# LayerNorm bank and token placement for the second feed-forward block, an earlier first-slab build in the projection tail, and filler matmuls with reordered statistics in the cold start

A Trainium2 kernel in raw Bass for eight cores, reviewed for correctness before it was run.

## The reference

~~~python
import numpy as np
import jax
import jax.numpy as jnp
def _softmax(x, axis=-1):
    return jax.nn.softmax(x, axis=axis)
def _gelu(x):
    return jax.nn.gelu(x, approximate=True)
def _silu(x):
    return jax.nn.silu(x)
def _sigmoid(x):
    return jax.nn.sigmoid(x)
def _layernorm(x, axis=-1, eps=1e-5):
    m = jnp.mean(x, axis=axis, keepdims=True)
    v = jnp.var(x, axis=axis, keepdims=True)
    return (x - m) / jnp.sqrt(v + eps)
def _scatter_add(tgt, idx, src, axis=0):
    return tgt.at[idx].add(src)
def _segment_sum(src, seg, n):
    return jax.ops.segment_sum(src, seg, n)
kernel_name = 'mk_macaron_d1_jaxref_1024_1448ea'
def setup_inputs(seed: int = 0):
    np.random.seed(seed)
    _w = jnp.asarray
    def _L0_attn_setup():
        import jax, jax.numpy as jnp
        import numpy as np
        DIM = 1024
        DIM_HEAD = 128
        HEADS = 8
        DIM_INNER = DIM_HEAD * HEADS
        key = jax.random.key(seed)
        k_x, k_qkv, k_out = jax.random.split(key, 3)
        x = jax.random.normal(k_x, (2, 2048, DIM), dtype=jnp.float32)
        gamma = jnp.ones((DIM,), dtype=jnp.float32)
        w_qkv = jax.random.uniform(k_qkv, (DIM_INNER * 3, DIM), dtype=jnp.float32, minval=-1.0, maxval=1.0) / np.sqrt(DIM)
        w_out = jax.random.uniform(k_out, (DIM, DIM_INNER), dtype=jnp.float32, minval=-1.0, maxval=1.0) / np.sqrt(DIM_INNER)
        return {'x': x, 'gamma': gamma, 'w_qkv': w_qkv, 'w_out': w_out}
    _L0_attn_in = _L0_attn_setup()
    def _L0_ffn_setup():
        import jax, jax.numpy as jnp
        import numpy as np
        LORA_DIM = 16
        LORA_TOKEN_INDEX = 1
        B, S, D, H = (4, 2048, 1024, 4096)
        key = jax.random.key(seed)
        ks = jax.random.split(key, 6)
        x = jax.random.normal(ks[0], (B, S, D), dtype=jnp.float32)
        W1 = jax.random.normal(ks[1], (H, D), dtype=jnp.float32) * 0.02
        b1 = jnp.zeros((H,), dtype=jnp.float32)
        W2 = jax.random.normal(ks[2], (D, H), dtype=jnp.float32) * 0.02
        b2 = jnp.zeros((D,), dtype=jnp.float32)
        scale = jnp.asarray(0.001, dtype=jnp.float32)
        return {'x': x, 'W1': W1, 'b1': b1, 'W2': W2, 'b2': b2, 'scale': scale}
    _L0_ffn_in = _L0_ffn_setup()
    _d = {
        "L0_attn_x": _L0_attn_in["x"],
        "L0_attn_gamma": _L0_attn_in["gamma"],
        "L0_attn_w_qkv": _L0_attn_in["w_qkv"],
        "L0_attn_w_out": _L0_attn_in["w_out"],
        "L0_ffn_W1": _L0_ffn_in["W1"],
        "L0_ffn_b1": _L0_ffn_in["b1"],
        "L0_ffn_W2": _L0_ffn_in["W2"],
        "L0_ffn_b2": _L0_ffn_in["b2"],
        "L0_ffn_scale": _L0_ffn_in["scale"],
    }
    _x0 = _d["L0_attn_x"]
    _d["L0_attn_x"] = jax.random.normal(jax.random.fold_in(jax.random.key(seed), 1), (16, 2048, 1024), dtype=_x0.dtype)
    del _x0
    return _d
def reference(L0_attn_x, L0_attn_gamma, L0_attn_w_qkv, L0_attn_w_out, L0_ffn_W1, L0_ffn_b1, L0_ffn_W2, L0_ffn_b2, L0_ffn_scale):
    def _L0_attn_ref(x, gamma, w_qkv, w_out):
        import jax, jax.numpy as jnp
        import numpy as np
        DIM = 1024
        DIM_HEAD = 128
        HEADS = 8
        DIM_INNER = DIM_HEAD * HEADS
        scale_norm = DIM ** 0.5
        scale_attn = DIM_HEAD ** (-0.5)
        l2 = jnp.sqrt(jnp.sum(x * x, axis=-1, keepdims=True))
        xn = x / jnp.maximum(l2, 1e-12) * scale_norm * gamma
        qkv = jnp.einsum('bnc,fc->bnf', xn, w_qkv)
        b, n, _ = qkv.shape
        qkv = qkv.reshape(b, n, 3, HEADS, DIM_HEAD)
        q, k, v = (qkv[:, :, 0], qkv[:, :, 1], qkv[:, :, 2])
        q = q * scale_attn
        sim = jnp.einsum('bihd,bjhd->bhij', q, k)
        causal_mask = jnp.triu(jnp.ones((n, n), dtype=bool), k=1)
        neg = -jnp.finfo(sim.dtype).max
        sim = jnp.where(causal_mask, neg, sim)
        attn = jax.nn.softmax(sim, axis=-1)
        out = jnp.einsum('bhij,bjhd->bihd', attn, v)
        out = out.reshape(b, n, DIM_INNER)
        return jnp.einsum('bnf,cf->bnc', out, w_out)
    def _L0_ffn_ref(x, W1, b1, W2, b2, scale):
        import jax, jax.numpy as jnp
        import numpy as np
        LORA_DIM = 16
        LORA_TOKEN_INDEX = 1
        B, S, D, H = (4, 2048, 1024, 4096)
        Bx, Sx, Dx = x.shape
        Hx = W1.shape[0]
        lt = jax.lax.dynamic_slice_in_dim(x, LORA_TOKEN_INDEX, LORA_DIM, axis=1)
        even = lt[:, ::2, :]
        odd = lt[:, 1::2, :]
        m1 = (even[:, :4, :, None] * odd[:, :4, None, :]).reshape(Bx, Hx, Dx)
        m2 = (even[:, 4:, :, None] * odd[:, 4:, None, :]).reshape(Bx, Dx, Hx)
        h = jnp.einsum('bsd,hd->bsh', x, W1) + scale * jnp.einsum('bsd,bhd->bsh', x, m1) + b1
        h = jax.nn.gelu(h, approximate=False)
        out = jnp.einsum('bsh,oh->bso', h, W2) + scale * jnp.einsum('bsh,boh->bso', h, m2) + b2
        return out
    x = L0_attn_x
    x = x + 0.5 * _L0_ffn_ref(_layernorm(x, axis=-1), L0_ffn_W1, L0_ffn_b1, L0_ffn_W2, L0_ffn_b2, L0_ffn_scale)
    x = x + _L0_attn_ref(_layernorm(x, axis=-1), L0_attn_gamma, L0_attn_w_qkv, L0_attn_w_out)
    x = x + 0.5 * _L0_ffn_ref(_layernorm(x, axis=-1), L0_ffn_W1, L0_ffn_b1, L0_ffn_W2, L0_ffn_b2, L0_ffn_scale)
    return x
~~~

## The kernel before

This version passed the check below.

Parts that the change does not touch are left out, as marked.

~~~python
import contextlib
import numpy as np
import ml_dtypes
import concourse.bass as bass
import concourse.mybir as mybir
F32 = mybir.dt.float32
BF16 = mybir.dt.bfloat16
AF = mybir.ActivationFunctionType
ALU = mybir.AluOpType
AX = mybir.AxisListType
bfnp = ml_dtypes.bfloat16
DM = 1024
S = 2048
BPC = 2
H = 4096
CC = 8
HC = 32
DH = 128
HEADS = 8
NHALF = 2
HPH = 4
SCALE_ATTN = DH ** -0.5
CUSH = 30.0
NT = 1024
LN_EPS = 1e-5
QO0, K0, V0 = 0, 5 * S, 8 * S
NSLAB = 24
SLABW = 4096
# ... lines 29 to 50 left out
COMPUTE_SIGS = (
# ... lines 52 to 56 left out
DMA_SIGS = ("ini", "late", "xp0", "xp1", "xp2", "xp3", "xr0", "xr1", "xr2", "xr3", "evw", "evq", "ev0", "ev1", "xs2", "fl0", "fl1", "wc0", "wc1", "wc2", "last") + tuple(
# ... lines 58 to 64 left out
def chunk_steps(st, seq, ti, q, nh):
# ... lines 66 to 69 left out
    return [(0, 8)]
def cold(st, seq, n0):
    return st == "f1" and seq == 0 and n0 < NT
def applied_by_pool(st, seq, n0, cc):
# ... lines 74 to 96 left out
USES = weight_uses()
USE_NO = {name: n for n, (name, _) in enumerate(USES)}
FEED = [n for n, (name, _) in enumerate(USES) if name[0] != "at"]
AHEAD = 3
UNITS = [(h, qb) for h in range(HEADS) for qb in range(4)]
# ... lines 102 to 107 left out
FIRST = [("v", 0, t) for t in range(8)]
# ... lines 109 to 111 left out
LATER = [("q", 1, 3), ("k", 1, 3)]
# ... lines 113 to 119 left out
HALVES = [(6, 6, 6, 6)] + [(6, 4, 5, 5)] * 5 + [(6, 5, 5, 2), (3, 3, 8, 8)]
TAIL = [(qb, oc) for oc in range(CC) for qb in (1, 2)] + [(3, oc) for oc in range(CC)]
# ... lines 122 to 209 left out
SCHED = attn_order()
S_BANK = (0, 1, 2)
SUM_OF = {i[4]: (i[5], i[3] // 4) for i in SCHED if i[0] == "pv"}
LAST_G = {i[5]: i[4] for i in SCHED if i[0] == "pv"}
LAST_OF = {}
# ... lines 215 to 217 left out
LAST_PROJ = [i[1:4] for i in SCHED if i[0] == "proj"][-1]
def emit(tables):
    nc = bass.Bass("TRN2", target_bir_lowering=False)
    C = host_constants()
    xT = nc.dram_tensor("xT", [BPC, CC, 128, S], F32, kind="ExternalInput").ap()
    outT = nc.dram_tensor("outT", [BPC, CC, 128, S], F32, kind="ExternalOutput").ap()
    wall = nc.dram_tensor("wall", [NSLAB, 128, SLABW], F32, kind="ExternalInput").ap()
    smallh = nc.dram_tensor("smallh", [128, SM_W], F32, kind="ExternalInput").ap()
    evd = nc.dram_tensor("evd", [2, 2, 16, DM], BF16, kind="Internal").ap()
    consts = {k: nc.inline_tensor(v, name=k).ap() for k, v in C.items()}
    with contextlib.ExitStack() as ctx:
        def sb(name, shape, dtype):
            return ctx.enter_context(nc.sbuf_tensor(name, shape, dtype))
        R = sb("R", [128, CC * S], F32)
# ... lines 232 to 257 left out
        b1c = small[:, SM_B1:SM_B1 + HC]
        gamc = small[:, SM_GAM:SM_GAM + CC]
        scol = small[:, SM_SCALE:SM_SCALE + 1]
        F = [xn[:, 8192 + 4096 * i: 12288 + 4096 * i].bitcast(F32) for i in range(2)]
        nsq = [t[:, 256 * i: 256 * (i + 1)].bitcast(BF16) for t in (tC, rstd) for i in range(2)]
        hi, lo = sqt[:, 0:512], sqt[:, 512:1024]
        shi, slo = pb[:, 3072:3584], pb[:, 3584:4096]
        evt = [pb[:, 1024 * i: 1024 * (i + 1)].bitcast(F32) for i in range(4)]
        ps = [ctx.enter_context(nc.psum_tensor(f"ps{i}", [128, 512], F32)) for i in range(8)]
        p7b = ps[7][:, :].bitcast(BF16)
        g = {}
        for name in COMPUTE_SIGS:
            g[name] = Sig(ctx.enter_context(nc.semaphore(name=name)), 1, tables.get(name))
        for name in DMA_SIGS:
            g[name] = Sig(ctx.enter_context(nc.semaphore(name=name)), 16, tables.get(name))
        def rsl(cc, t0, w=512):
            return R[:, cc * S + t0: cc * S + t0 + w]
        def xsl(st, cc, n0, w=512):
            slot = (n0 // 512) if st == "at" else (n0 // 512) % 2
            c0 = slot * 4096 + cc * 512 + n0 % 512
            return xn[:, c0:c0 + w]
        def h_act(hc, nh):
            return arena[:, hc * NT + nh * 512: hc * NT + (nh + 1) * 512]
# ... lines 281 to 300 left out
        def evicter(kind, h):
            return "proj_evd" if h >= (1 if kind == "v" else 2) else "proj_ev"
        def qcol(h, nb):
            return (QO0 + h * S if h < 5 else V0 + (h - 5) * S) + nb * 512
        def kcol(h, t0):
            return K0 + (h % 3) * S + t0
        def vcol(hh, kt):
            return V0 + hh * 4 * S + kt * 512
        def ln_places(st, n0):
            if n0 % NT == 0:
                return rstd if (st, n0) == ("f2", 0) else tB, tA, rstd, 6, 7
            return tC, tC, tC, 5, 4 if (st, n0) == ("at", 1536) else 7
        def four_squares(st, seq, n0):
            return n0 < NT and st != "at" and fresh(st, seq, 0)
        def sq_place(st, seq, n0, cc):
            if four_squares(st, seq, n0):
                return xn[:, 4096 + (cc % 4) * 512: 4608 + (cc % 4) * 512]
            return sqt[:, (cc % 2) * 512:(cc % 2 + 1) * 512]
        def pooled(st, seq, n0):
            return not (n0 < NT and st != "at" and fresh(st, seq, 0))
# ... lines 321 to 324 left out
        def pool_sum(st, seq, n0):
            return (st == "f2" and n0 < NT) or (cold(st, seq, n0) and n0 > 0)
        def even_place(n):
            return ps[even_bank(n)] if even_on_pe(n) else ev[n % 2]
# ... lines 329 to 350 left out
        def tensor_program(pe):
            freed = {}
            def bank_free(b):
                if b in freed:
                    name, key = freed[b]
                    pe.wait_ge(g[name].sem, g[name].at(key))
            def ln_mean(st, seq, n0):
# ... lines 358 to 362 left out
                elif split_mean(st, seq, n0):
                    pe.wait_ge(g["shi"].sem, g["shi"].at(k))
                    pe.wait_ge(g["slo"].sem, g["slo"].at(k))
                    pe.matmul(ps[b][:, :], meanb[:, :], shi, start=True, stop=False)
                    pe.matmul(ps[b][:, :], meanb[:, :], slo, start=False, stop=True).then_inc(
                        g["sum_mm"].sem, g["sum_mm"].up(k))
                    freed[b] = ("sub", (k, CC - 1))
                    return
                else:
                    pe.wait_ge(g["add"].sem, g["add"].at((k, 6)))
                pe.matmul(ps[b][:, :], meanf[:, :], src[:, :], start=True, stop=True).then_inc(
                    g["sum_mm"].sem, g["sum_mm"].up(k))
                freed[b] = ("sub", (k, CC - 1))
            def ln_square(st, seq, n0, cc):
                k = (st, seq, n0)
                b = ln_places(st, n0)[4]
                if cc == 0:
                    bank_free(b)
                pe.wait_ge(g["sq"].sem, g["sq"].at((k, cc)))
                pe.matmul(ps[b][:, :], meanb[:, :], sq_place(st, seq, n0, cc), start=(cc == 0), stop=(cc == CC - 1)).then_inc(g["sq_mm"].sem, g["sq_mm"].up((k, cc)))
                freed[b] = ("var", k)
            def ln_four(st, seq, n0, half):
                k = (st, seq, n0)
                b = ln_places(st, n0)[4]
                if half == 0:
                    bank_free(b)
                pe.wait_ge(g["sqa"].sem, g["sqa"].at((k, 4 * half + 3)))
                pe.matmul(ps[b][:, :], meanb[:, :], sqt[:, 512:1024], start=(half == 0), stop=(half == 1)).then_inc(
                    g["sq_mm"].sem, g["sq_mm"].up((k, 4 * half + 3)))
                freed[b] = ("var", k)
            def turn_tokens(st, seq):
                pe.wait_ge(g["tok"].sem, g["tok"].at((st, seq)))
                bank_free(7)
                for cc in range(CC):
                    i = pe.transpose(p7b[0:16, cc * 128:(cc + 1) * 128], tk[:, cc * 16:(cc + 1) * 16], ident[:, :])
                i.then_inc(g["tr_mm"].sem, g["tr_mm"].up((st, seq)))
                freed[7] = ("lq_ev", (st, seq))
            def even_row(n):
                _, st, seq, ti, j = USES[n][0]
                pe.wait_ge(g["lt_ev"].sem, g["lt_ev"].at((st, seq)))
                bank_free(even_bank(n))
                pe.matmul(ps[even_bank(n)][:, :], ident[0:16, 0:1].broadcast_to([16, 128]),
                          lt_place(st, seq)[:, j * 512:(j + 1) * 512], start=True, stop=True).then_inc(g["even_mm"].sem, g["even_mm"].up(n))
                freed[even_bank(n)] = ("wbt", (n, 1))
            def w2_side(st, seq, ti, n, t):
                norms = next_norms(st, seq, ti)
                if norms is None:
                    return
                a, b = norms
                for k, n1 in ((a, 2), (b, 7)):
                    if n == n1 and t == 1:
                        ln_four(*k, 0)
                    if n == n1 + 1 and t == 2:
                        ln_four(*k, 1)
                if st == "f1" and ti == 1:
                    for n0, half in {(11, 1): ((1024, 0),), (13, 0): ((1536, 0),), (15, 1): ((1024, 1),)}.get((n, t), ()):
                        ln_four("at", seq, n0, half)
                    if n == 15 and t == 1:
                        ln_mean("at", seq, 1024)
                if n == 3 and t == 1:
                    ln_mean(*a)
                if n == 5 and t == 1:
                    ln_mean(*b)
                if n == 11 and t == 1 and a[0] == "f1" and a[2] == 0:
                    turn_tokens("f1", a[1])
            def ffn(st, seq):
                f = (st, seq)
                for ti in range(2):
                    t0 = ti * NT
                    base = USE_NO[("w1", st, seq, ti, 0)]
                    for n, (q, nh) in enumerate(quads(st, seq, ti)):
# ... lines 434 to 437 left out
                        if len(steps) == 1:
                            pe.wait_ge(g["xnd"].sem, g["xnd"].at((st, seq, n0, CC - 1)))
                        for c0, c1 in steps:
                            for i in range(4):
                                if c0 == 0:
                                    bank_free(i)
                                for cc in range(c0, c1):
                                    if i == 0 and cc % 4 == 0:
                                        pe.wait_ge(g["wbt"].sem, g["wbt"].at((use, cc // 4)))
                                    if i == 0 and len(steps) > 1:
                                        done = g["xnp" if applied_by_pool(st, seq, n0, cc) else "xnd"]
                                        pe.wait_ge(done.sem, done.at((st, seq, n0, cc)))
                                    m = pe.matmul(ps[i][:, :], wt[:, cc * 512 + i * 128: cc * 512 + (i + 1) * 128],
                                                  xsl(st, cc, n0), start=(cc == 0), stop=(cc == CC - 1))
                                if c1 == CC:
                                    m.then_inc(g["h_mm"].sem, g["h_mm"].up((f, ti, q, nh, i)))
                                    freed[i] = ("gelu", (f, ti, q, nh, i))
                            if cold(st, seq, n0) and n == 0 and 1 <= c0 <= 3:
                                for cc in ((0, 1), (2, 3), (4, 5, 6, 7))[c0 - 1]:
                                    ln_square(st, seq, 512, cc)
                                if c0 == 2:
                                    ln_mean(st, seq, 512)
                    for n in range(16):
                        oc, nh = n // 2, n % 2
                        use = USE_NO[("w2", st, seq, ti, oc)]
                        wt = wb[use % 3]
                        b = n % 4
                        bank_free(b)
                        pe.wait_ge(g["gelu"].sem, g["gelu"].at((f, ti, 7, nh, 3)))
                        for k in range(HC):
                            if k % 16 == 0:
                                pe.wait_ge(g["wbt"].sem, g["wbt"].at((use, k // 16)))
                            m = pe.matmul(ps[b][:, :], wt[:, k * 128:(k + 1) * 128], h_act(k // 4 + 8 * (k % 4), nh),
                                          start=(k == 0), stop=(k == HC - 1))
                            if k % 8 == 7:
                                if k == HC - 1:
                                    m.then_inc(g["w2_mm"].sem, g["w2_mm"].up((f, ti, oc, nh)))
                                w2_side(st, seq, ti, n, k // 8)
                        freed[b] = ("w2_ev", (f, ti, oc, nh))
            def start():
                for cc in range(CC):
                    ln_square("f1", 0, 0, cc)
                ln_mean("f1", 0, 0)
                pe.wait_ge(g["ini"].sem, g["ini"].at("all"))
                turn_tokens("f1", 0)
                even_row(0)
                even_row(1)
            def attn(seq):
                wo = {}
                def out_projection(qb, oc, b, f0, f1, first, last):
                    if oc == 0:
                        pe.wait_ge(g["oaev"].sem, g["oaev"].at((seq, (12 if f1 == HPH else 28) + qb)))
                    for f8 in range(f0, f1):
                        hh, fc = f8 // HPH, f8 % HPH
                        if hh not in wo:
                            wo[hh] = attn_slab(pe, ("at", seq, hh, 3))
                        o0 = qcol(f8, qb)
                        m = pe.matmul(ps[b][:, :], wo[hh][:, fc * 1024 + oc * 128: fc * 1024 + (oc + 1) * 128],
                                      arena[:, o0:o0 + 512], start=(first and f8 == f0), stop=(last and f8 == f1 - 1))
                    if last and f1 == HPH:
                        m.then_inc(g["op_mm"].sem, g["op_mm"].up((seq, "p0", qb, oc)))
                        freed[b] = ("resa", (seq, "p0", qb, oc))
                    elif last:
                        m.then_inc(g["op_mm"].sem, g["op_mm"].up((seq, qb, oc)))
                        freed[b] = ("ope" if tail_on_pool(qb, oc) else "resa", (seq, qb, oc))
                pe.wait_ge(g["late"].sem, g["late"].at("all"))
                turn, scoring, groups = 0, False, 0
                for item in SCHED:
                    what = item[0]
                    if what in ("proj", "op", "p0", "norm", "bound"):
                        rot = (6, 7) if scoring else (0, 1, 2)
                        b = rot[turn % len(rot)]
                    if what == "proj":
                        _, kind, h, nb, half = item
                        if half == 0:
                            if groups == 2:
                                ln_four("at", seq, 1536, 1)
                                ln_mean("at", seq, 1536)
                            groups += 1
                            bank_free(b)
                            wt = attn_slab(pe, ("at", seq, h // (1 if kind == "v" else 4), "qkv".index(kind)))
                            pe.wait_ge(g["xnd"].sem,
                                       g["xnd"].at(("at", seq, (nb // 4 if kind == "v" else nb) * 512, CC - 1)))
                        for cc in range(4 * half, 4 * half + 4):
                            if kind == "v":
                                m = pe.matmul(ps[b][:, :], xsl("at", cc, nb * 128, 128),
                                              wt[:, cc * 512:(cc + 1) * 512], start=(cc == 0), stop=(cc == CC - 1))
                            else:
                                c0 = cc * 512 + (h % 4) * 128
                                m = pe.matmul(ps[b][:, :], wt[:, c0:c0 + 128], xsl("at", cc, nb * 512),
                                              start=(cc == 0), stop=(cc == CC - 1))
                        if half == 1:
# ... lines 530 to 552 left out
                    elif what == "bound":
                        h = item[1]
                        bank_free(b)
                        pe.wait_ge(g["nmask"].sem, g["nmask"].at((seq, "k", h)))
                        pe.matmul(ps[b][:, 0:8], meanf[:, :], nrd[:, :], start=True, stop=True).then_inc(
                            g["bnd_mm"].sem, g["bnd_mm"].up((seq, h)))
                        freed[b] = ("nprod", (seq, h, 0))
                        turn += 1
                    elif what == "s":
# ... lines 562 to 573 left out
                        pe.matmul(ps[b][:, w0:512], arena[:, k0:k0 + 128], arena[:, q0 + w0:q0 + 512],
                                  start=True, stop=True).then_inc(g["s_mm"].sem, g["s_mm"].up((seq, gi)))
                        freed[b] = ("exp", (seq, gi))
                    elif what == "pv":
# ... lines 578 to 605 left out
                    elif what == "comb":
# ... lines 607 to 611 left out
                        pe.wait_ge(g["lo"].sem, g["lo"].at((seq, ui)))
                        pe.matmul(ps[5][:, :], partb[:, :], hi, start=True, stop=False)
                        pe.matmul(ps[5][:, :], partb[:, :], lo, start=False, stop=True).then_inc(
                            g["comb"].sem, g["comb"].up((seq, ui)))
                ln_mean("f2", seq, 0)
                for n, (qb, oc) in enumerate(TAIL):
                    bank_free(n % 4)
                    out_projection(qb, oc, n % 4, 0 if qb == 1 else HPH, HEADS, True, True)
                    for cc in {1: (4, 5), 2: (6, 7)}.get(n, ()):
                        ln_square("f2", seq, 0, cc)
                    for cc in {11: (0, 1), 13: (2, 3), 15: (4, 5), 17: (6,), 19: (7,)}.get(n, ()):
                        ln_square("f2", seq, 512, cc)
                    if n == 7:
                        turn_tokens("f2", seq)
                    if n == 12:
                        even_row(USE_NO[("w1", "f2", seq, 0, 0)])
                    if n == 21:
                        ln_mean("f2", seq, 512)
                        even_row(USE_NO[("w1", "f2", seq, 0, 1)])
            pe.wait_ge(g["cst"].sem, g["cst"].at("all"))
            for seq in range(BPC):
                if seq == 0:
                    start()
                ffn("f1", seq)
                attn(seq)
                ffn("f2", seq)
        def scalar_program(act):
            held = {}
            def free(name):
                for s, k in held.get(name, ()):
                    act.wait_ge(g[s].sem, g[s].at(k))
            def ln_square(st, seq, n0, cc):
                k = (st, seq, n0)
                r_ready(act, st, seq, n0, cc)
                slot = f"xq{cc % 4}" if four_squares(st, seq, n0) else f"sqt{cc % 2}"
                free(slot)
                act.activation(sq_place(st, seq, n0, cc), rsl(cc, n0), AF.Square).then_inc(g["sq"].sem, g["sq"].up((k, cc)))
# ... lines 649 to 659 left out
            def ln_rstd(st, seq, n0):
                k = (st, seq, n0)
                _, mus, dev, _, _ = ln_places(st, n0)
                if dev is rstd:
                    free("rstd")
                act.wait_ge(g["var"].sem, g["var"].at(k))
                act.activation(dev[:, :], mus[:, :], AF.Ln, bias=cols[:, 1:2] if st == "at" else cols[:, 0:1]).then_inc(
                    g["lnv"].sem, g["lnv"].up(k))
                act.wait_ge(g["lnv"].sem, g["lnv"].at(k))
                act.activation(dev[:, :], dev[:, :], AF.Exp, scale=-0.5).then_inc(g["rstd"].sem, g["rstd"].up(k))
                held["tA"] = [("xnd", (st, seq, n0, CC - 1))]
                held["rstd"] = [("xnd", (st, seq, n0, CC - 1))]
            def ln_squares(st, seq, n0, cc0=0, cc1=CC):
                for cc in range(cc0, cc1):
                    ln_square(st, seq, n0, cc)
            def tokens(st, seq):
                lt = lt_place(st, seq)
                free("lt")
                free("sqt0")
                free("sqt1")
                act.wait_ge(g["tr_mm"].sem, g["tr_mm"].at((st, seq)))
                act.copy(lt, p7b[0:16, :]).then_inc(g["lt_ev"].sem, g["lt_ev"].up((st, seq)))
                free(f"odd{(2 * seq + (st == 'f2')) % 2}")
                odd = tk[:, :].rearrange("p (c t) -> p c t", c=CC)[:, :, 1:16:2].rearrange("p c i -> p i c")
                act.mul(odd_at(st, seq)[:, :].rearrange("p (i c) -> p i c", c=CC), odd, scol).then_inc(
                    g["odd"].sem, g["odd"].up((st, seq)))
                par = (2 * seq + (st == "f2")) % 2
                act.wait_ge(g["lt_ev"].sem, g["lt_ev"].at((st, seq)))
                act.dma_start(evd[par][0], lt).then_inc(g["evw"].sem, g["evw"].up((st, seq)))
                if not fresh(st, seq, 0):
                    act.wait_ge(g["evw"].sem, g["evw"].at((st, seq)))
                act.copy(sqt[0:16, :].rearrange("t (b s o) -> t b s o", b=2, s=4),
                         p7b[0:16, :].rearrange("t (b o s) -> t b s o", b=2, s=4)).then_inc(
                    g["lq_ev"].sem, g["lq_ev"].up((st, seq)))
                act.wait_ge(g["lq_ev"].sem, g["lq_ev"].at((st, seq)))
                act.dma_start(evd[par][1], sqt[0:16, :]).then_inc(g["evq"].sem, g["evq"].up((st, seq)))
                held["sqt0"] = held["sqt1"] = [("evq", (st, seq))]
                held["lt"] = [("evw", (st, seq))]
                if fresh(st, seq, 0):
                    held["lt"].append(("even_mm", USE_NO[("w1", st, seq, 0, 1)]))
                held[f"odd{par}"] = [("wbt", (USE_NO[("w2", st, seq, 1, 7)], 1))]
            def front(st, seq):
                act.wait_ge(g["cst"].sem, g["cst"].at("warm"))
                act.activation(nrx[:, 0:1], nrx[:, 1:2], AF.Ln).then_inc(g["warm"].sem, g["warm"].up(0))
                ln_squares(st, seq, 0, 0, 4)
                ini = g["ini"]
                for dst, src in ((ident, consts["ident_bf"]), (small, smallh)):
                    act.dma_start(dst[:, :], src).then_inc(ini.sem, ini.up("all"))
                ln_squares(st, seq, 0, 4, CC)
                act.wait_ge(g["cst"].sem, g["cst"].at("all"))
                ln_musq(st, seq, 0)
                mean_copy(st, seq, 0)
                ln_rstd(st, seq, 0)
                act.wait_ge(ini.sem, ini.at("all"))
                act.mul(b2half[:, :], small[:, SM_B2:SM_B2 + CC], 0.5).then_inc(g["b2h"].sem, g["b2h"].up(0))
                act.wait_ge(g["b2h"].sem, g["b2h"].at(0))
                tokens(st, seq)
                ln_squares(st, seq, 512)
                ln_musq(st, seq, 512)
                mean_copy(st, seq, 512)
                ln_rstd(st, seq, 512)
            def mean_copy(st, seq, n0):
                act.copy(evt[n0 // 512][:, :], ps[ln_places(st, n0)[3]][:, :]).then_inc(
                    g["mcopy"].sem, g["mcopy"].up((st, seq, n0)))
            def ffn(st, seq):
                f = (st, seq)
                for ti in range(2):
# ... lines 727 to 769 left out
            def attn(seq):
                act.wait_ge(g["res"].sem, g["res"].at((seq, "f1", CC - 1, S - 512)))
                turn, scoring, groups = 0, False, 0
                for item in SCHED:
# ... lines 774 to 778 left out
                    if what == "proj" and item[4] == 1:
# ... lines 780 to 784 left out
                            continue
                        act.wait_ge(g["proj_mm"].sem, g["proj_mm"].at((seq, kind, h, nb)))
                        if kind == "q":
                            i = act.mul(arena[:, qcol(h, nb):qcol(h, nb) + 512], ps[b][:, :], float(SCALE_ATTN))
                        elif kind == "k":
                            i = act.copy(arena[:, kcol(h, nb * 512):kcol(h, nb * 512) + 512], ps[b][:, :])
                        else:
                            i = act.copy(arena[:, vcol(h, nb):vcol(h, nb) + 512], ps[b][:, :])
                        i.then_inc(g["proj_ev"].sem, g["proj_ev"].up((seq, kind, h, nb)))
                        if groups == 2:
                            ln_musq("at", seq, 1536)
                        if groups == 5:
                            ln_rstd("at", seq, 1536)
                        groups += 1
                    elif what == "tail":
                        _, h, qb, ui = item
                        rec = tA if ui % 2 == 0 else tB
                        if ui == len(UNITS) - 1:
                            ln_squares("f2", seq, 0, 0, 4)
                        if ui >= 2:
                            act.wait_ge(g["oaev"].sem, g["oaev"].at((seq, ui - 2)))
# ... lines 806 to 839 left out
                for n, (qb, oc) in enumerate(TAIL):
# ... lines 841 to 844 left out
                    if i >= 4:
                        act.wait_ge(g["resp"].sem, g["resp"].at((seq,) + copied[i - 4]))
                    act.copy(evt[i % 4][:, :], ps[n % 4][:, :]).then_inc(g["ope"].sem, g["ope"].up((seq, qb, oc)))
                    if i == 2:
                        tokens("f2", seq)
# ... lines 850 to 859 left out
        def vector_program(dve):
# ... lines 861 to 885 left out
            def ln_var(st, seq, n0):
# ... lines 887 to 889 left out
                _, mus, _, _, b = ln_places(st, n0)
                dve.tensor_sub(mus[:, :], ps[b][:, :], mus[:, :]).then_inc(g["var"].sem, g["var"].up(k))
            def ln_one(st, seq, n0, cc):
                k = (st, seq, n0)
                _, _, dev, b, _ = ln_places(st, n0)
                if cc == 0:
                    dve.wait_ge(g["rstd"].sem, g["rstd"].at(k))
                    free("tB")
                    free("xn")
                t = tB if cc % 2 == 0 else tA
                mine = [c for c in range(cc) if c % 2 == cc % 2 and not applied_by_pool(st, seq, n0, c)]
                if mine:
                    dve.wait_ge(g["xnd"].sem, g["xnd"].at((st, seq, n0, mine[-1])))
                dve.tensor_sub(t[:, :], rsl(cc, n0), ps[b][:, :]).then_inc(g["sub"].sem, g["sub"].up((k, cc)))
                dve.wait_ge(g["sub"].sem, g["sub"].at((k, cc)))
# ... lines 905 to 907 left out
                else:
                    i = dve.tensor_mul(xsl(st, cc, n0), t[:, :], dev[:, :])
                i.then_inc(g["xnd"].sem, g["xnd"].up((st, seq, n0, cc)))
                held["tB"] = [("xnd", (st, seq, n0, CC - 1))]
                if dev is tC:
                    held["tC"] = [("xnd", (st, seq, n0, CC - 1))]
            def first_tokens(st, seq):
                _, _, dev, b, _ = ln_places(st, 0)
                dve.wait_ge(g["rstd"].sem, g["rstd"].at((st, seq, 0)))
                free("tk")
                t3 = tkf[:, :].rearrange("p (c t) -> p c t", c=CC)
# ... lines 919 to 922 left out
                dve.wait_ge(g["tsub"].sem, g["tsub"].at((st, seq)))
                dve.tensor_mul(tk[:, :].rearrange("p (c t) -> p c t", c=CC), t3, dev3).then_inc(
                    g["tok"].sem, g["tok"].up((st, seq)))
                held["tk"] = [("tok", (st, seq)), ("tr_mm", (st, seq)), ("odd", (st, seq))]
            def ln_apply(st, seq, n0, c0=0):
                for cc in range(c0, CC):
                    if not applied_by_pool(st, seq, n0, cc):
                        ln_one(st, seq, n0, cc)
            def make(n, half):
                kind, st, seq, ti, j = USES[n][0]
                if half == 0:
# ... lines 934 to 1009 left out
            def start():
                ln_sum("f1", 0, 0)
                ln_var("f1", 0, 0)
                first_tokens("f1", 0)
                ln_one("f1", 0, 0, 0)
                ln_one("f1", 0, 0, 1)
                make(0, 0)
                ln_one("f1", 0, 0, 2)
                ln_one("f1", 0, 0, 3)
                make(0, 1)
                ln_var("f1", 0, 512)
                ln_one("f1", 0, 0, 7)
            def attn(seq):
                def residual(key, qb, oc, b):
                    dve.wait_ge(g["op_mm"].sem, g["op_mm"].at(key))
                    if key == (seq, 3, oc):
                        dve.wait_ge(g["resa"].sem, g["resa"].at((seq, "p0", 3, oc)))
                    dve.tensor_add(rsl(oc, qb * 512), rsl(oc, qb * 512), ps[b][:, :]).then_inc(
                        g["resa"].sem, g["resa"].up(key))
                for cc in range(CC):
                    ln_one("at", seq, 1024, cc)
                    if cc == 2:
                        ln_var("at", seq, 1536)
                ln_apply("at", seq, 1536)
                held["nsq"] = [("xnd", ("at", seq, 1536, CC - 1))]
                dve.wait_ge(g["late"].sem, g["late"].at("all"))
                turn, scoring = 0, False
                for item in SCHED:
# ... lines 1038 to 1066 left out
                    elif what == "sq":
# ... lines 1068 to 1072 left out
                        c0 = qcol(h, nb) if kind == "q" else kcol(h, nb * 512)
                        dve.tensor_mul(nsq[nb], arena[:, c0:c0 + 512], arena[:, c0:c0 + 512]).then_inc(
                            g["nsq"].sem, g["nsq"].up((seq, kind, h, nb)))
                    elif what == "norm":
# ... lines 1077 to 1110 left out
                    elif what == "out":
# ... lines 1112 to 1116 left out
                        dve.tensor_mul(arena[:, o0:o0 + 512], ps[3 + ui % 2][:, :], rec[:, :]).then_inc(
                            g["oaev"].sem, g["oaev"].up((seq, ui)))
                held["tB"] = [("oaev", (seq, 31))]
                held["xn"] = [("proj_mm", (seq,) + LAST_PROJ)]
                slab = USE_NO[("w1", "f2", seq, 0, 0)]
                for n, (qb, oc) in enumerate(TAIL):
                    if tail_on_pool(qb, oc):
                        continue
                    residual((seq, qb, oc), qb, oc, n % 4)
                    if (qb, oc) == (1, 1):
                        ln_var("f2", seq, 0)
                    if (qb, oc) == (1, 2):
                        first_tokens("f2", seq)
                    for cc in {(1, 3): (0, 1), (1, 4): (2,), (1, 5): (3, 4), (1, 6): (5,), (1, 7): (6, 7)}.get((qb, oc), ()):
                        ln_one("f2", seq, 0, cc)
                    if (qb, oc) == (3, 2):
                        make(slab, 0)
                make(slab, 1)
            for seq in range(BPC):
                if seq == 0:
                    start()
                ffn("f1", seq)
                attn(seq)
                ffn("f2", seq)
        def gpsimd_program(pool):
            held = {}
            def attn_load(n):
# ... lines 1144 to 1161 left out
            def ln_apply(st, seq, n0):
                dev = ln_places(st, n0)[2]
                pool.wait_ge(g["mcopy"].sem, g["mcopy"].at((st, seq, n0)))
                pool.wait_ge(g["rstd"].sem, g["rstd"].at((st, seq, n0)))
                if n0 > 0:
                    pool.wait_ge(g["even_mm"].sem, g["even_mm"].at(1))
                    pool.wait_ge(g["evw"].sem, g["evw"].at((st, seq)))
                for cc in range(CC):
                    if applied_by_pool(st, seq, n0, cc):
                        t = evt[2]
                        if held.get("t"):
                            pool.wait_ge(g["xnp"].sem, g["xnp"].at(held["t"]))
                        pool.tensor_sub(t[:, :], rsl(cc, n0), evt[n0 // 512][:, :]).then_inc(
                            g["subp"].sem, g["subp"].up((st, seq, n0, cc)))
                        pool.wait_ge(g["subp"].sem, g["subp"].at((st, seq, n0, cc)))
                        pool.tensor_mul(xsl(st, cc, n0), t[:, :], dev[:, :]).then_inc(
                            g["xnp"].sem, g["xnp"].up((st, seq, n0, cc)))
                        held["t"] = (st, seq, n0, cc)
            def start():
                cst = g["cst"]
                pool.memset(nrx[:, 0:4], 1.0).then_inc(cst.sem, cst.up("warm"))
                pool.memset(meanb[:, :], 1.0 / DM)
                pool.memset(meanf[:, :], 1.0 / DM)
                pool.memset(onesb[:, :], 1.0)
                pool.memset(partb[:, :], 1.0 / 32)
                pool.memset(cols[:, 0:1], LN_EPS)
                pool.memset(cols[:, 1:2], 1e-30).then_inc(cst.sem, cst.up("all"))
                for j in range(7):
                    ln_add("f1", 0, 512, j)
                ln_apply("f1", 0, 0)
                ln_apply("f1", 0, 512)
            def add_squares(k, c0, c1):
                s = square_sum(k[0], k[2])
                for cc in range(c0, c1):
                    if cc % 4 == 0:
                        continue
# ... lines 1198 to 1238 left out
            def attn(seq):
# ... lines 1240 to 1243 left out
                for item in SCHED:
# ... lines 1245 to 1251 left out
                    elif what == "s" and item[3] >= 4 * item[2]:
                        _, h, qb, kt, gi, ui = item
                        c0 = (gi % 8) * 512 + 128 * (kt - 4 * qb)
                        pool.wait_ge(g["exp"].sem, g["exp"].at((seq, gi)))
                        pool.tensor_mul(pb[:, c0:c0 + 128], pb[:, c0:c0 + 128], tri[:, :]).then_inc(
                            g["mask"].sem, g["mask"].up((seq, gi)))
                    elif what == "op" and item[4] == 0 and item[3] >= 2:
# ... lines 1259 to 1297 left out
        def sync_program(sp):
# ... lines 1299 to 1320 left out
            for k, n in enumerate(FEED):
# ... lines 1322 to 1331 left out
                for half in range(2):
# ... lines 1333 to 1336 left out
                    ld = g[f"fl{half}"]
                    sp.dma_start(F[half][:, :], wall[slab][:, half * 2048:(half + 1) * 2048]).then_inc(ld.sem, ld.up(n))
                    if k == 0 and half == 0:
                        x_block(1)
# ... lines 1341 to 1402 left out
~~~

## The change

The change shortens two exposed stretches. At the cold start it keeps TensorE's clock up with filler matmuls and moves half of the second block's square sums ahead of the first weight slab's matmuls. In the attention tail it moves the second feed-forward block's token transposes to bank 4, keeps its first reciprocal deviation in PSUM bank 7, and swaps the banks of its second block's statistics. DVE can then build both halves of the first weight slab earlier. A few statistics matmuls are issued slightly later so that PE does not stall on them.

~~~diff
--- before.py
+++ after.py
@@ -263,9 +263,10 @@
         hi, lo = sqt[:, 0:512], sqt[:, 512:1024]
         shi, slo = pb[:, 3072:3584], pb[:, 3584:4096]
         evt = [pb[:, 1024 * i: 1024 * (i + 1)].bitcast(F32) for i in range(4)]
         ps = [ctx.enter_context(nc.psum_tensor(f"ps{i}", [128, 512], F32)) for i in range(8)]
-        p7b = ps[7][:, :].bitcast(BF16)
+        token_bank = {"f1": 7, "f2": 4}
+        token_rows = {st: ps[b][0:16, :].bitcast(BF16) for st, b in token_bank.items()}
         g = {}
         for name in COMPUTE_SIGS:
             g[name] = Sig(ctx.enter_context(nc.semaphore(name=name)), 1, tables.get(name))
         for name in DMA_SIGS:
@@ -306,10 +307,14 @@
             return K0 + (h % 3) * S + t0
         def vcol(hh, kt):
             return V0 + hh * 4 * S + kt * 512
         def ln_places(st, n0):
+            if (st, n0) == ("f2", 0):
+                return rstd, tA, ps[7], 6, 7
+            if (st, n0) == ("f2", 512):
+                return tC, tC, tC, 7, 5
             if n0 % NT == 0:
-                return rstd if (st, n0) == ("f2", 0) else tB, tA, rstd, 6, 7
+                return tB, tA, rstd, 6, 7
             return tC, tC, tC, 5, 4 if (st, n0) == ("at", 1536) else 7
         def four_squares(st, seq, n0):
             return n0 < NT and st != "at" and fresh(st, seq, 0)
         def sq_place(st, seq, n0, cc):
@@ -379,9 +384,9 @@
                 if cc == 0:
                     bank_free(b)
                 pe.wait_ge(g["sq"].sem, g["sq"].at((k, cc)))
                 pe.matmul(ps[b][:, :], meanb[:, :], sq_place(st, seq, n0, cc), start=(cc == 0), stop=(cc == CC - 1)).then_inc(g["sq_mm"].sem, g["sq_mm"].up((k, cc)))
-                freed[b] = ("var", k)
+                freed[b] = ("xnd", (st, seq, n0, CC - 1)) if (st, n0) == ("f2", 0) else ("var", k)
             def ln_four(st, seq, n0, half):
                 k = (st, seq, n0)
                 b = ln_places(st, n0)[4]
                 if half == 0:
@@ -391,13 +396,13 @@
                     g["sq_mm"].sem, g["sq_mm"].up((k, 4 * half + 3)))
                 freed[b] = ("var", k)
             def turn_tokens(st, seq):
                 pe.wait_ge(g["tok"].sem, g["tok"].at((st, seq)))
-                bank_free(7)
+                bank_free(token_bank[st])
                 for cc in range(CC):
-                    i = pe.transpose(p7b[0:16, cc * 128:(cc + 1) * 128], tk[:, cc * 16:(cc + 1) * 16], ident[:, :])
+                    i = pe.transpose(token_rows[st][:, cc * 128:(cc + 1) * 128], tk[:, cc * 16:(cc + 1) * 16], ident[:, :])
                 i.then_inc(g["tr_mm"].sem, g["tr_mm"].up((st, seq)))
-                freed[7] = ("lq_ev", (st, seq))
+                freed[token_bank[st]] = ("lq_ev", (st, seq))
             def even_row(n):
                 _, st, seq, ti, j = USES[n][0]
                 pe.wait_ge(g["lt_ev"].sem, g["lt_ev"].at((st, seq)))
                 bank_free(even_bank(n))
@@ -411,12 +416,12 @@
                 a, b = norms
                 for k, n1 in ((a, 2), (b, 7)):
                     if n == n1 and t == 1:
                         ln_four(*k, 0)
-                    if n == n1 + 1 and t == 2:
+                    if n == n1 + 1 and t == 3:
                         ln_four(*k, 1)
                 if st == "f1" and ti == 1:
-                    for n0, half in {(11, 1): ((1024, 0),), (13, 0): ((1536, 0),), (15, 1): ((1024, 1),)}.get((n, t), ()):
+                    for n0, half in {(11, 1): ((1024, 0),), (13, 0): ((1536, 0),), (15, 2): ((1024, 1),)}.get((n, t), ()):
                         ln_four("at", seq, n0, half)
                     if n == 15 and t == 1:
                         ln_mean("at", seq, 1024)
                 if n == 3 and t == 1:
@@ -451,12 +456,12 @@
                                                   xsl(st, cc, n0), start=(cc == 0), stop=(cc == CC - 1))
                                 if c1 == CC:
                                     m.then_inc(g["h_mm"].sem, g["h_mm"].up((f, ti, q, nh, i)))
                                     freed[i] = ("gelu", (f, ti, q, nh, i))
-                            if cold(st, seq, n0) and n == 0 and 1 <= c0 <= 3:
-                                for cc in ((0, 1), (2, 3), (4, 5, 6, 7))[c0 - 1]:
+                            if cold(st, seq, n0) and n == 0:
+                                for cc in {1: (4, 5), 2: (6, 7)}.get(c0, ()):
                                     ln_square(st, seq, 512, cc)
-                                if c0 == 2:
+                                if c0 == 4:
                                     ln_mean(st, seq, 512)
                     for n in range(16):
                         oc, nh = n // 2, n % 2
                         use = USE_NO[("w2", st, seq, ti, oc)]
@@ -473,16 +478,24 @@
                                 if k == HC - 1:
                                     m.then_inc(g["w2_mm"].sem, g["w2_mm"].up((f, ti, oc, nh)))
                                 w2_side(st, seq, ti, n, k // 8)
                         freed[b] = ("w2_ev", (f, ti, oc, nh))
+            def warm(count):
+                for _ in range(count):
+                    pe.matmul(ps[0][:, :], meanb[:, :], sqt[:, 0:512], start=True, stop=True)
             def start():
                 for cc in range(CC):
                     ln_square("f1", 0, 0, cc)
                 ln_mean("f1", 0, 0)
+                warm(16)
                 pe.wait_ge(g["ini"].sem, g["ini"].at("all"))
                 turn_tokens("f1", 0)
+                warm(3)
                 even_row(0)
                 even_row(1)
+                for cc in range(4):
+                    ln_square("f1", 0, 512, cc)
+                warm(6)
             def attn(seq):
                 wo = {}
                 def out_projection(qb, oc, b, f0, f1, first, last):
                     if oc == 0:
@@ -509,9 +522,9 @@
                         b = rot[turn % len(rot)]
                     if what == "proj":
                         _, kind, h, nb, half = item
                         if half == 0:
-                            if groups == 2:
+                            if groups == 3:
                                 ln_four("at", seq, 1536, 1)
                                 ln_mean("at", seq, 1536)
                             groups += 1
                             bank_free(b)
@@ -622,14 +635,15 @@
                     for cc in {11: (0, 1), 13: (2, 3), 15: (4, 5), 17: (6,), 19: (7,)}.get(n, ()):
                         ln_square("f2", seq, 512, cc)
                     if n == 7:
                         turn_tokens("f2", seq)
-                    if n == 12:
+                    if n == 10:
                         even_row(USE_NO[("w1", "f2", seq, 0, 0)])
                     if n == 21:
                         ln_mean("f2", seq, 512)
                         even_row(USE_NO[("w1", "f2", seq, 0, 1)])
             pe.wait_ge(g["cst"].sem, g["cst"].at("all"))
+            warm(14)
             for seq in range(BPC):
                 if seq == 0:
                     start()
                 ffn("f1", seq)
@@ -677,9 +691,9 @@
                 free("lt")
                 free("sqt0")
                 free("sqt1")
                 act.wait_ge(g["tr_mm"].sem, g["tr_mm"].at((st, seq)))
-                act.copy(lt, p7b[0:16, :]).then_inc(g["lt_ev"].sem, g["lt_ev"].up((st, seq)))
+                act.copy(lt, token_rows[st]).then_inc(g["lt_ev"].sem, g["lt_ev"].up((st, seq)))
                 free(f"odd{(2 * seq + (st == 'f2')) % 2}")
                 odd = tk[:, :].rearrange("p (c t) -> p c t", c=CC)[:, :, 1:16:2].rearrange("p c i -> p i c")
                 act.mul(odd_at(st, seq)[:, :].rearrange("p (i c) -> p i c", c=CC), odd, scol).then_inc(
                     g["odd"].sem, g["odd"].up((st, seq)))
@@ -688,9 +702,9 @@
                 act.dma_start(evd[par][0], lt).then_inc(g["evw"].sem, g["evw"].up((st, seq)))
                 if not fresh(st, seq, 0):
                     act.wait_ge(g["evw"].sem, g["evw"].at((st, seq)))
                 act.copy(sqt[0:16, :].rearrange("t (b s o) -> t b s o", b=2, s=4),
-                         p7b[0:16, :].rearrange("t (b o s) -> t b s o", b=2, s=4)).then_inc(
+                         token_rows[st].rearrange("t (b o s) -> t b s o", b=2, s=4)).then_inc(
                     g["lq_ev"].sem, g["lq_ev"].up((st, seq)))
                 act.wait_ge(g["lq_ev"].sem, g["lq_ev"].at((st, seq)))
                 act.dma_start(evd[par][1], sqt[0:16, :]).then_inc(g["evq"].sem, g["evq"].up((st, seq)))
                 held["sqt0"] = held["sqt1"] = [("evq", (st, seq))]
@@ -712,10 +726,11 @@
                 ln_rstd(st, seq, 0)
                 act.wait_ge(ini.sem, ini.at("all"))
                 act.mul(b2half[:, :], small[:, SM_B2:SM_B2 + CC], 0.5).then_inc(g["b2h"].sem, g["b2h"].up(0))
                 act.wait_ge(g["b2h"].sem, g["b2h"].at(0))
+                ln_squares(st, seq, 512, 0, 4)
                 tokens(st, seq)
-                ln_squares(st, seq, 512)
+                ln_squares(st, seq, 512, 4, CC)
                 ln_musq(st, seq, 512)
                 mean_copy(st, seq, 512)
                 ln_rstd(st, seq, 512)
             def mean_copy(st, seq, n0):
@@ -790,9 +805,9 @@
                             i = act.copy(arena[:, kcol(h, nb * 512):kcol(h, nb * 512) + 512], ps[b][:, :])
                         else:
                             i = act.copy(arena[:, vcol(h, nb):vcol(h, nb) + 512], ps[b][:, :])
                         i.then_inc(g["proj_ev"].sem, g["proj_ev"].up((seq, kind, h, nb)))
-                        if groups == 2:
+                        if groups == 3:
                             ln_musq("at", seq, 1536)
                         if groups == 5:
                             ln_rstd("at", seq, 1536)
                         groups += 1
@@ -1016,10 +1031,10 @@
                 make(0, 0)
                 ln_one("f1", 0, 0, 2)
                 ln_one("f1", 0, 0, 3)
                 make(0, 1)
+                ln_one("f1", 0, 0, 7)
                 ln_var("f1", 0, 512)
-                ln_one("f1", 0, 0, 7)
             def attn(seq):
                 def residual(key, qb, oc, b):
                     dve.wait_ge(g["op_mm"].sem, g["op_mm"].at(key))
                     if key == (seq, 3, oc):
@@ -1126,13 +1141,16 @@
                     if (qb, oc) == (1, 1):
                         ln_var("f2", seq, 0)
                     if (qb, oc) == (1, 2):
                         first_tokens("f2", seq)
-                    for cc in {(1, 3): (0, 1), (1, 4): (2,), (1, 5): (3, 4), (1, 6): (5,), (1, 7): (6, 7)}.get((qb, oc), ()):
+                    for cc in {(1, 3): (0, 1), (1, 4): (2, 3)}.get((qb, oc), ()):
+                        ln_one("f2", seq, 0, cc)
+                    if (qb, oc) == (1, 5):
+                        make(slab, 0)
+                    for cc in {(1, 5): (4,), (1, 6): (5, 6), (1, 7): (7,)}.get((qb, oc), ()):
                         ln_one("f2", seq, 0, cc)
                     if (qb, oc) == (3, 2):
-                        make(slab, 0)
-                make(slab, 1)
+                        make(slab, 1)
             for seq in range(BPC):
                 if seq == 0:
                     start()
                 ffn("f1", seq)
@@ -1179,8 +1197,9 @@
                         held["t"] = (st, seq, n0, cc)
             def start():
                 cst = g["cst"]
                 pool.memset(nrx[:, 0:4], 1.0).then_inc(cst.sem, cst.up("warm"))
+                pool.memset(sqt[:, 0:512], 1.0)
                 pool.memset(meanb[:, :], 1.0 / DM)
                 pool.memset(meanf[:, :], 1.0 / DM)
                 pool.memset(onesb[:, :], 1.0)
                 pool.memset(partb[:, :], 1.0 / 32)
~~~

## The check

The check is the build for the chip, then a run in the instruction-level simulator with its race detector on. The run must end, and the outputs must be finite and agree with the reference within bounds. The ways it can end:

A. it passes
B. a data race: two accesses to the same memory (SBUF, PSUM or DRAM) that nothing orders, a PSUM bank conflict among them
C. a semaphore race: a wait that different increments can meet, or an increment or clear that is not ordered with a wait and can change what the wait sees
D. deadlock or hang: instructions wait on each other for ever, whether the build finds the cycle, the simulator stops, or the run times out
E. NaN or inf turns up in an output or on the way
F. wrong values: finite, but they differ from the reference by more than the check allows
G. a read of memory that was never written or still holds another tile's data, or an access out of bounds
H. the build refuses the kernel: no space, an operand or instruction that the hardware rules do not allow, or a check of the builder such as low-precision accumulation
I. the chip stops the program with an error

## The review, before the run

**Filler matmuls and `sqt` (least trusted).** `warm` makes PE read `sqt[:, 0:512]` on all 128 partitions with no wait and no increment. Each call site has to be ordered against every writer of `sqt`.
- Pool's `memset(sqt[:, 0:512], 1.0)` precedes the memset that raises `cst` "all". PE waits for that, so the first read is ordered.
- `warm(14)` and `warm(16)` precede the transposes in PE order. ACT's `tokens` waits for `tr_mm`, so these reads finish before ACT writes `sqt`.
- `warm(3)` stands after `turn_tokens("f1", 0)`, whose last transpose already raised `tr_mm`. ACT passes that wait and copies `lt`, scales `odd`, waits for its own `lt_ev`, and runs `act.copy(sqt[0:16, :]...)`. That copy writes all 1024 columns of partitions 0–15, so it overlaps the filler's moving operand on 16 × 512 elements.
- No wait on ACT covers those three reads. `free("sqt0")` and `free("sqt1")` find nothing held on this first use. The `evw` wait is skipped when fresh, and would not name PE anyway. PE's `lt_ev` wait in `even_row(0)` points from ACT to PE and comes after the reads.
- By duration the fillers probably finish during ACT's 1024-column `lt` copy, but that is timing, not order. This is an unordered write after read.
- `warm(6)` follows `ln_square("f1", 0, 512, 0)`, whose `bank_free(7)` waits for `lq_ev`, so it reads after the copy. Later `sqt` writes follow `var` or `h_mm`, which follow these reads.

**Filler output, bank 0.** Only PE touches it before the first `h_mm` group, which restarts with `start=True`. Safe.

**Cold statistics.** ACT squares 0–3 of block 512 go to the `xq` slots after `sq_mm` of block 0. Squares 4–7 wait for `sq_mm(512, 0..3)`, which PE now issues in `start`. That needs tokens and possibly `make(0, 1)`, but nothing later on ACT. `ln_mean` now follows the step at `c0 == 4`. If that step covers chunk 7, `ln_one(…, 7)` now precedes `ln_var(512)`, so no cycle forms. `chunk_steps` is hidden, so a step starting at 4 is assumed.

**Bank 7 in the second block.** PE sums squares, DVE reads them in `ln_var`, ACT waits for `var` and writes Ln then Exp, and DVE waits for `rstd`. The bank is released by `("xnd", (st, seq, n0, CC - 1))`. `ln_mean("f2", seq, 512)` at n = 21 waits for that, and DVE reaches it at (1,7), n = 14. The multiply takes `t` from SBUF and one PSUM operand, which is legal. All eight chunks are on DVE, so Pool never reads `ps[7]`.

**Banks 4 and 5.** Transposes use `bank_free(4)` and record `lq_ev`. An even row in bank 4 at n = 10 then waits for that. `even_bank` is hidden, but the old order rules out bank 6 for that row, since it would already have deadlocked. Squares of block 512 in bank 5 use `bank_free` and release on `var`.

**Tail deadlock.** DVE's `make(slab, 0)` after (1,5) needs the even row at n = 10. PE gets there with residuals (1,2), (1,3) and ACT's tokens, all earlier. If it must also wait for the first output slab, PE still reaches n = 14 using only residuals already done. `make(slab, 1)` at n = 18 precedes the second even row at n = 21.

**Shifted statistics.** `t == 3`, `(15, 2)` and `groups == 3` move on PE with matching waits. ACT's `ln_musq` moves to group 3 as well. The order of `sqt[:, 512:1024]` consumers is unchanged.

**Shapes and numerics.** `token_rows` is a [16, 1024] BF16 view of one bank, as before. The deviation stays F32. Filler results are never read.

A: 0.14, B: 0.75, C: 0.01, D: 0.05, E: 0.01, F: 0.01, G: 0.01, H: 0.02, I: 0.00

Forecast: B.

## The result

The version failed with a data race.

~~~text
RaceCondition: Single-core race (core 0)
WRITE(sqt) without proper synchronization with prior op READ(sqt) which is PE instruction #50, but this WRITE is only synchronized with PE instructions through #47.
Prior Instruction I-108 :  PE Matmult out=[dt.float32@ps0_set:[[512, 128], [1, 512]]] in=[dt.bfloat16@sqt_set:[[1024, 128], [1, 512]], dt.bfloat16@meanb_set:[[128, 128], [1, 128]]] start_tensor_calc=True stop_tensor_calc=True tile_size=(128, 128) tile_position=(0, 0) 
Current Instruction I-16616 : ACT TensorCopy out=[dt.bfloat16@sqt_set:[[1024, 16], [1, 1024]]] in=[dt.bfloat16@ps7_set:[[1024, 16], [512, 2], [1, 4], [4, 128]]]  update:S[lq_ev]++1
~~~

## The repair

A later version passed the same check. Against the failing version:

~~~diff
--- before.py
+++ after.py
@@ -475,19 +475,19 @@
                             m = pe.matmul(ps[b][:, :], wt[:, k * 128:(k + 1) * 128], h_act(k // 4 + 8 * (k % 4), nh),
                                           start=(k == 0), stop=(k == HC - 1))
                             if k % 8 == 7:
                                 if k == HC - 1:
                                     m.then_inc(g["w2_mm"].sem, g["w2_mm"].up((f, ti, oc, nh)))
                                 w2_side(st, seq, ti, n, k // 8)
                         freed[b] = ("w2_ev", (f, ti, oc, nh))
             def warm(count):
                 for _ in range(count):
-                    pe.matmul(ps[0][:, :], meanb[:, :], sqt[:, 0:512], start=True, stop=True)
+                    pe.matmul(ps[0][:, :], meanb[:, :], shi, start=True, stop=True)
             def start():
                 for cc in range(CC):
                     ln_square("f1", 0, 0, cc)
                 ln_mean("f1", 0, 0)
                 warm(16)
                 pe.wait_ge(g["ini"].sem, g["ini"].at("all"))
                 turn_tokens("f1", 0)
                 warm(3)
                 even_row(0)
@@ -1192,19 +1192,19 @@
                         pool.tensor_sub(t[:, :], rsl(cc, n0), evt[n0 // 512][:, :]).then_inc(
                             g["subp"].sem, g["subp"].up((st, seq, n0, cc)))
                         pool.wait_ge(g["subp"].sem, g["subp"].at((st, seq, n0, cc)))
                         pool.tensor_mul(xsl(st, cc, n0), t[:, :], dev[:, :]).then_inc(
                             g["xnp"].sem, g["xnp"].up((st, seq, n0, cc)))
                         held["t"] = (st, seq, n0, cc)
             def start():
                 cst = g["cst"]
                 pool.memset(nrx[:, 0:4], 1.0).then_inc(cst.sem, cst.up("warm"))
-                pool.memset(sqt[:, 0:512], 1.0)
+                pool.memset(shi, 1.0)
                 pool.memset(meanb[:, :], 1.0 / DM)
                 pool.memset(meanf[:, :], 1.0 / DM)
                 pool.memset(onesb[:, :], 1.0)
                 pool.memset(partb[:, :], 1.0 / 32)
                 pool.memset(cols[:, 0:1], LN_EPS)
                 pool.memset(cols[:, 1:2], 1e-30).then_inc(cst.sem, cst.up("all"))
                 for j in range(7):
                     ln_add("f1", 0, 512, j)
                 ln_apply("f1", 0, 0)
~~~

## Which parts matter

Each of these was run through the same check:

- only the part of the repair at lines 484 to 484 (from `pe.matmul(ps[0][:, :], meanb[:, :], sqt[:, 0:512], start=True, stop=Tr`) of the failing version: read memory that it had not written, or went out of bounds ("RuntimeError: Attempt to read data for sbuf tensor pb (id: 17) accessed memory that's uninitialized")
- only the part of the repair at lines 1201 to 1201 (from `pool.memset(sqt[:, 0:512], 1.0)`) of the failing version: read memory that it had not written, or went out of bounds ("RuntimeError: Attempt to read data for sbuf tensor sqt (id: 16) accessed memory that's uninitialized")

## Why

The fault lies in where `warm(3)` stands. The filler is `pe.matmul(ps[0][:, :], meanb[:, :], sqt[:, 0:512], start=True, stop=True)`. It waits for nothing and raises nothing. In `start`, PE issues `turn_tokens("f1", 0)`, whose last transpose carries `tr_mm`, and only then `warm(3)`.

On the other side, ACT's `tokens` waits for `tr_mm` and copies `lt`, and ends its use of the bank with `act.copy(sqt[0:16, :].rearrange(...)`. That copy writes all 1024 columns of partitions 0–15 and raises `lq_ev`. It therefore overlaps the filler's moving operand on 16 × 512 elements. `tr_mm` tells ACT that PE has finished the transposes. It says nothing about the three fillers issued behind them. On ACT's first pass the report shows no other wait that covers them. PE's wait for `lt_ev` in `even_row(0)` runs from ACT to PE and comes after the fillers, so it cannot order them before the copy.

The numbers in the message agree. Counting only matmuls and transposes, PE issues 14 fillers, 8 square sums, the mean, 16 fillers and 8 transposes. If the mean is a single matmul, that makes 14 + 8 + 1 + 16 + 8 = 47. The three fillers are then 48, 49 and 50. The tool says the write is synchronized through #47 and conflicts with #50, which would be the last transpose and the last filler. The branch that `ln_mean("f1", 0, 0)` takes is partly left out, so this count is a match and not a proof. The operands need no count. The read is a matmul into `ps0` from `sqt` and `meanb`, and the write is the 16-partition copy from `ps7` that updates `lq_ev`.

The repair changes two lines. The filler's moving operand becomes `shi`, which is `pb[:, 3072:3584]`, and this removes the overlap with the token copy. The second line moves the memset to `shi`, because nothing else has written those columns by then. The part runs show that the two lines must go together. With only the matmul moved, `pb` is read uninitialized. With only the memset moved, `sqt` is read uninitialized. Neither partial run reported the race.

This is a cure: ACT no longer writes what the fillers read in this stretch. The visible cold-start users of `pb` stay below column 3072. `mean_copy` writes `evt[0]` and `evt[1]`, which are columns 0–2047, and Pool's temporary `evt[2]` is columns 2048–3071. `evt[3]` and the split mean's `shi` do overlap the new operand. In the visible code `evt[3]` is written in the attention tail, much later; the lines that say when the split mean's `shi` is written are left out. The passing run reported no race there.

The rest of the change has nothing to do with the failure: bank 4 for the tokens, bank 7 for the deviation, the earlier `make` calls and the shifted `ln_four` positions. All of it is still present in the version that passed. Issuing those three fillers before the transposes, so that `tr_mm` covers them, should also order the pair, but that is not run.

The runs do not settle whether other filler reads of `sqt` would have been reported after this one, since the printed report names one pair.

## On a chip

By the code, no harm to the values is to be expected: a read does not alter ACT's copy, and the fillers' sums in `ps[0]` are discarded when the first real group restarts with `start=True`. The Trainium skill's page "Trainium Architecture — The Big Picture" calls unsynchronised access to the same memory a real hazard, but here the matmul that could read a half-changed operand has its result discarded. This rests on the code, and no chip run is shown.

## The review in hindsight

The review named the fault and chose the right letter. The deciding step was to ask, for each `warm` call site separately, which semaphore a later writer of `sqt` waits for. It found that `warm(3)` "stands after `turn_tokens("f1", 0)`, whose last transpose already raised `tr_mm`". It then named the write that follows, `act.copy(sqt[0:16, :]...)`, and the size of the overlap, 16 × 512 elements. The tool's operands are exactly that pair.

It also closed the tempting excuses. `lt_ev` "points from ACT to PE", and the likely finish of the fillers during the `lt` copy "is timing, not order". Its clearance of the bank changes, the tail order and the shifted statistics is borne out by the repaired version, which keeps them all and passes. No real flaw shows.

## What to carry to other kernels

A filler instruction whose result is thrown away still reads its operands, and the race detector holds it to the same rules as real work. For each place such a filler is issued, find the next writer of its operand and check that what this writer waits for proves the filler complete, for example a semaphore raised by the filler itself or by a later matmul, and not only one raised by an instruction in front of it. It is safer to give fillers an operand that nothing else writes in that stretch, and to move the memset that initialises it in the same edit: in this kernel, moving either alone read uninitialized memory.
